# A change to a kernel

A Trainium2 kernel in raw Bass. Each change is traced through the code before it is run; then its result is given, and at the end why.

## The kernel

This version passes the check below. Parts that the changes do not touch are left out, as marked.

~~~python
from contextlib import ExitStack
import concourse.bass as bass
from concourse import mybir
ALU = mybir.AluOpType
ACT = mybir.ActivationFunctionType
AX = mybir.AxisListType
F32 = mybir.dt.float32
BF16 = mybir.dt.bfloat16
FP16 = mybir.dt.float16
I32 = mybir.dt.int32
F32R = mybir.dt.float32r
P = 128
ROUND = 1.5 * 2.0 ** 23
# ... lines 14 to 17 left out
class Count:
    def __init__(self, sem):
        self.sem, self.value = sem, 0
    def up(self, by=1):
        self.value += by
        return self.sem, by
    def now(self):
        return self.sem, self.value
def over(ap, axis, n):
    shape = list(ap.shape)
    shape.insert(axis, n)
    return ap.unsqueeze(axis).broadcast_to(shape)
# ... lines 30 to 33 left out
def build(nc, ins, out):
    N, D = ins["x"].shape
    E = ins["src"].shape[0]
    HEADS, C = ins["L0_gnn_att"].shape
    F = ins["L0_gnn_W1"].shape[1]
    LAYERS = ins["L1_gnn_W"].shape[0]
    NB = -(-N // P)
    NP = NB * P
    LAST = N - (NB - 1) * P
    KC = D // P
    FC = F // P
    EP = 125
    EJ = E // EP
    LOW = 32
    HIGH = NP // LOW
    HPB = P // LOW
    PACK = 2048
    PAIR = 2 * P
    NG = (E + NB * (PAIR - 1)) // PAIR
    NC = 2 * NG
    SG = P // HEADS
    SK = NC // SG
    RUN = SK * P
# ... lines 57 to 60 left out
    SPLITS = 2
    TW = D + HEADS
    ZRING = 2
    QUAD = 2 * PAIR
# ... lines 65 to 76 stand in the diff
        def sb(name, shape, dt=F32):
            return ctx.enter_context(nc.sbuf_tensor(name, shape, dt))
        left_table = nc.dram_tensor("left_table", (NP, TW), F32, kind="Internal").ap()
        bank = ctx.enter_context(nc.psum_tensor("bank", [P, 8, 512], F32))
# ... lines 81 to 83 left out
        iota = sb("iota", [P, max(NC, EJ)])
        minus_own = sb("minus_own", [P, 1])
        is_head = sb("is_head", [P, HEADS])
        is_run = sb("is_run", [P, SG])
# ... lines 88 to 112 left out
        SIZE = (nc.sbuf_usable_end - arena_at) // 32 * 8
        arena = sb("arena", [P, SIZE])
        class Plan:
            def __init__(self, at, end=SIZE, base=arena):
                self.at, self.end, self.base = at, end, base
            def room(self, words):
                assert self.at + words <= self.end, (self.at, words, self.end)
                self.at += words
                return self.at - words
            def take(self, *shape, dt=F32):
                size = 1
                for n in shape:
                    size *= n
                words = size if dt in (F32, I32) else -(-size // 2)
                at = self.room(words)
                ap = self.base[:, at:at + words]
                if dt is not F32:
                    ap = ap.bitcast(dt)
                if len(shape) > 1:
                    names = " ".join(f"a{i}" for i in range(len(shape)))
                    ap = ap.rearrange(f"p ({names}) -> p {names}", **{f"a{i}": n for i, n in enumerate(shape)})
                return ap
            def rounded(self, name, *shape):
                size = 1
                for n in shape:
                    size *= n
                at = self.room(size)
                t = nc.alloc_sbuf_tensor_at(name, [P, *shape], F32R, offset=arena_at + 4 * at)
                return t[(slice(None),) * (1 + len(shape))]
        W1_AT = SIZE - KC * F
# ... lines 143 to 148 left out
        src_of = plan.take(NC, dt=I32)
        src_low = plan.take(NC)
        code = plan.take(NC)
        key = plan.take(NC)
# ... lines 153 to 158 left out
        plan = Plan(0, W1_AT - EARLY)
        xr_hi, xr_lo = plan.rounded("xr_hi", NB, D), plan.rounded("xr_lo", NB, D)
        linear = plan.rounded("linear", NB, 2, HEADS)
        after_right = plan.at
        w_left = plan.take(KC, D)
        w_right = plan.take(KC, D)
        trans = [plan.take(KC, P) for _ in range(3)]
        wa = plan.take(2, KC, HEADS)
        att_linear = plan.take(D)
        tile = [plan.take(TW) for _ in range(4)]
        scratch = plan.take(NG * (NB - 1) + NG + 4 * NC)
        ranked = Plan(W1_AT).take(HIGH * EJ)
        in_counts = lambda: Plan(0, NB * NP, counts[:, :, :].rearrange("p b n -> p (b n)"))
        sort = in_counts()
        digit = sort.take(EJ, dt=BF16)
        digits = sort.take(HIGH, EJ, dt=BF16)
# ... lines 175 to 193 stand in the diff
        rows_y = [plan.take(2, D) for _ in range(2)]
        gap_t = plan.take(QUAD)
        hot_t = [plan.rounded(f"hot_t{i}", QUAD) for i in range(2)]
        score = plan.take(NC, HEADS)
        plan = in_counts()
        key_rows = plan.take(SK, P)
# ... lines 200 to 203 left out
        ends = plan.take(4 * SG)
        small = plan.take(9 * SG)
        carry_rows = plan.take(2 * SG)
# ... lines 207 to 217 left out
        hot = [plan.take(P) for _ in range(4)]
# ... lines 219 to 255 left out
        rows3 = [plan.take(D) for _ in range(2)]
        PAD_FROM = LAST // 32 * 32
        R0 = slice(0, EP)
        H8 = slice(0, HEADS)
        edge_view = lambda ap: ap.rearrange("(p j) -> p j", j=EJ)
# ... lines 261 to 263 left out
        at = 0
        for name, n in (("L0_gnn_ln1_g", KC), ("L0_gnn_ln1_b", KC), ("L0_gnn_ln2_g", KC), ("L0_gnn_ln2_b", KC),
                        ("L1_gnn_ln_g", KC * LAYERS), ("L1_gnn_ln_b", KC * LAYERS), ("L0_gnn_b1", FC)):
            vectors[name] = at
            vector_rows.append((name, at, n))
            at += n
        assert at == VECTORS
        column = lambda name, k: columns[:, vectors[name] + k:vectors[name] + k + 1]
# ... lines 272 to 278 stand in the diff
            for _ in range(steps):
                next(program, None)
        def beside(program, steps, j):
            advance(program, (j + 1) * steps // EJ - j * steps // EJ)
# ... lines 283 to 297 left out
        d_again = [sem(f"again{i}_in") for i in range(DEPTH)]
        d_w2 = [sem(f"w2_{i}_in") for i in range(len(W2_PARTS) - 1)]
        d_x2, d_layer_w, d_layer_b, d_out = sem("x_again_in"), sem("layer_w_in"), sem("layer_b_in"), sem("rows_out")
        vo, ao, to, go = count("vector_order"), count("scalar_order"), count("tensor_order"), count("gpsimd_order")
# ... lines 302 to 309 stand in the diff
        att_split, att_weighted, att_folded = count("att_split"), count("att_weighted"), count("att_folded")
        right_hi, right_split = count("right_hi"), count("right_split")
        twice_normed, biased = count("twice_normed"), count("biased")
        x_turned, trans_ready, projected, tile_ready = count("x_turned"), count("trans_ready"), count("projected"), count("tile_ready")
        slots_ready, keys_laid, keys_turned, keys_copied = count("slots_ready"), count("keys_laid"), count("keys_turned"), count("keys_copied")
        halves_ready, z_primed, local_spread, hot_t_ready = count("halves_ready"), count("z_primed"), count("local_spread"), count("hot_t_ready")
        seeded, rows_added, rows_weighted, pair_scored = count("seeded"), count("rows_added"), count("rows_weighted"), count("pair_scored")
        sources_kept, linear_added, targets_kept = count("sources_kept"), count("linear_added"), count("targets_kept")
        scores_laid, scores_turned, ends_laid, ends_summed = count("scores_laid"), count("scores_turned"), count("ends_laid"), count("ends_summed")
        carries_laid, carries_spread, shifted_down, exp_ready = count("carries_laid"), count("carries_spread"), count("shifted_down"), count("exp_ready")
        exp_turned, agg_zero, weights_ready = count("exp_turned"), count("agg_zero"), count("weights_ready")
        message, hot_ready, tile_summed, sums_added = count("message"), count("hot_ready"), count("tile_summed"), count("sums_added")
        edge_hots, pair_counted, counts_copied, counts_apart = count("edge_hots"), count("pair_counted"), count("counts_copied"), count("counts_apart")
        in_degree, den_ready, att_added, att_added_pool = count("in_degree"), count("den_ready"), count("att_added"), count("att_added_pool")
        normed, rows_turned, rows_moved, rows_hi, rows_lo, rest_added = count("normed"), count("rows_turned"), count("rows_moved"), count("rows_hi"), count("rows_lo"), count("rest_added")
# ... lines 325 to 332 left out
        def sync(s):
            s.dma_start(src_in[R0, :], edge_view(ins["src"])).then_inc(d_edges, 16)
            s.dma_start(dst_in[R0, :], edge_view(ins["dst"])).then_inc(d_edges, 16)
            s.dma_start(x_in[:, 0:NB - 1, :], ins["x"][0:(NB - 1) * P, :].rearrange("(b p) d -> p b d", p=P)).then_inc(d_x, 16)
            s.wait_ge(padded.sem, 1)
            s.dma_start(x_in[0:LAST, NB - 1, :], ins["x"][(NB - 1) * P:N, :]).then_inc(d_x, 16)
            for name, at, n in vector_rows:
                src = ins[name]
                if len(src.shape) == 2:
                    src = src.rearrange("l d -> (l d)")
                s.dma_start(columns_in[at:at + n, :], src.rearrange("(k p) -> k p", p=P)).then_inc(d_vectors, 16)
# ... lines 344 to 348 left out
            for b in range(NB):
                s.wait_ge(tile_ready.sem, 2 * b + 1)
# ... lines 351 to 357 left out
            s.wait_ge(tile_summed.sem, NC)
# ... lines 359 to 389 left out
        def gpsimd(g):
            g.memset(x_in[PAD_FROM:P, NB - 1, :], 0.0).then_inc(*padded.up())
            g.wait_ge(*padded.now())
            g.iota(digits[:, DIGITS_BY_VECTOR:LOW, :], [[1, LOW - DIGITS_BY_VECTOR], [0, EJ]], base=DIGITS_BY_VECTOR, channel_multiplier=0,
                   allow_small_or_imprecise_dtypes=True).then_inc(*digits_low.up())
# ... lines 395 to 397 left out
            g.affine_select(out=ident[:, :], in_=ident[:, :], compare_op=ALU.not_equal, fill=1.0,
                            base=0, pattern=[[-1, P]], channel_multiplier=1)
            g.affine_select(out=earlier, in_=ones[:, :], compare_op=ALU.is_ge, fill=0.0,
                            base=-1, pattern=[[1, P]], channel_multiplier=-1)
            g.iota(iota[:, :], [[1, max(NC, EJ)]], base=0, channel_multiplier=0, allow_small_or_imprecise_dtypes=True)
# ... lines 403 to 408 stand in the diff
            g.wait_ge(d_w, 32)
            g.wait_ge(att_split.sem, 1)
            for p, w in zip(products, (w_left, w_right)):
                g.tensor_tensor(p.rearrange("p (k n) -> p k n", n=D), w, over(att_linear, 1, KC), ALU.mult).then_inc(*att_weighted.up())
            g.wait_ge(d_bias, 32)
            def split_right(b):
                g.wait_ge(right_hi.sem, b + 1)
                g.tensor_tensor(xr_lo[:, b, :], tile[2 * (b % 2) + 1][:, 0:D], as_float(xr_hi[:, b, :]), ALU.subtract)
                g.tensor_tensor(linear[:, b, 1, :], tile[2 * (b % 2) + 1][:, D:TW], as_float(linear[:, b, 0, :]), ALU.subtract).then_inc(*right_split.up())
            steps_done = 0
            for b in range(NB):
                g.wait_ge(twice_normed.sem, b + 1)
                g.tensor_tensor(state[:, b, :], state[:, b, :], gat_bias, ALU.add).then_inc(*biased.up())
                if b % TWO == TWO - 1:
# ... lines 423 to 440 stand in the diff
                    g.indirect_dma_start(out=gathered[n % DEPTH][:, i, :], out_offset=None, in_=left_table,
                                         in_offset=bass.IndirectOffsetOnAxis(ap=src_of[:, c:c + 1], axis=0)).then_inc(landed[n % DEPTH], 16)
            g.wait_ge(slots_ready.sem, 1)
# ... lines 444 to 456 left out
            for b in range(GROUP, NB):
                a3 = agg[:, b, :].rearrange("p (h c) -> p h c", c=C)
                g.tensor_tensor(a3, a3, over(agg_den[:, b, 0:HEADS], 2, C), ALU.mult).then_inc(*go.up())
# ... lines 460 to 471 left out
            for b in range(NB - 1, 0, -1):
                own_columns, before = counts[:, :, b * P:(b + 1) * P], counts[:, :, (b - 1) * P:b * P]
                g.tensor_tensor(own_columns, own_columns, before, ALU.subtract).then_inc(*counts_apart.up())
# ... lines 475 to 482 left out
        def tensor(t):
            def turn(rows_ap, psum, done):
                for k in range(KC):
                    ins_ = t.transpose(bank[:, psum, k * P:(k + 1) * P], rows_ap[:, k * P:(k + 1) * P], ident[:, :])
                ins_.then_inc(*done.up())
            def projections():
# ... lines 489 to 497 left out
                for b in range(NB):
# ... lines 499 to 501 left out
                    for side, w in enumerate((w_left, w_right)):
                        t.wait_ge(trans_ready.sem, b + 1)
                        t.wait_ge(d_w, 32)
                        if b:
                            t.wait_ge(tile_ready.sem, 2 * (b - 1) + side + 1)
# ... lines 507 to 510 left out
                        t.wait_ge(att_folded.sem, 2)
                        for k in range(KC):
                            ins_ = t.matmul(bank[:, 4 + side, 0:HEADS], trans[b % 3][:, k, :], wa[:, side, k, :], start=(k == 0), stop=(k == KC - 1))
                        ins_.then_inc(*projected.up())
# ... lines 515 to 527 stand in the diff
                t.matmul(bank[R0, 6, 0:radix], ones[R0, R0], shifted[R0, 0:radix], start=True, stop=False)
                t.matmul(bank[R0, 6, 0:radix], earlier[R0, R0], per_digit[R0, 0:radix], start=False, stop=True).then_inc(*digit_starts.up())
            t.wait_ge(constants.sem, 1)
            t.wait_ge(d_vectors, 16 * len(vector_rows))
            t.transpose(bank[:, 7, 0:VECTORS], columns_in[0:VECTORS, :], ident[0:VECTORS, 0:VECTORS]).then_inc(*vectors_turned.up())
            projecting = projections()
            digit_sums(LOW)
            advance(projecting, sum(NORM_STEPS) + LOW_STEPS)
            pick(0, EP, EJ, lambda j: beside(projecting, COLUMN_STEPS, j))
            advance(projecting, HIGH_STEPS)
            digit_sums(HIGH)
            t.wait_ge(base_ready.sem, 1)
            t.wait_ge(columns_ready.sem, 1)
            t.matmul(bank[:, 7, 0:HIGH], ones[R0, :], total[R0, 0:HIGH], start=True, stop=True).then_inc(*block_sums.up())
            advance(projecting, PLACE_STEPS)
            pick(1, P, NC, lambda j: None)
            t.wait_ge(keys_laid.sem, 1)
            for k in range(SK):
                ins_ = t.transpose(flat[:, k * P:(k + 1) * P], key_rows[:, k, :], ident[:, :])
            ins_.then_inc(*keys_turned.up())
            def spread_local(m):
                if m == 0:
                    t.wait_ge(halves_ready.sem, 1)
                if m >= 2:
                    t.wait_ge(hot_t_ready.sem, m - 1)
                for q in range(QUAD // P):
                    c = QUAD // P * m + q
                    ins_ = t.matmul(bank[:, 4 + m % 2, q * P:(q + 1) * P], local_half[:, c:c + 1].broadcast_to([P, P]), ident_half, start=True, stop=True)
                ins_.then_inc(*local_spread.up())
            def add_right(n):
                at = t.value_load(block_of[0:1, n:n + 1], min_val=0, max_val=NB - 1)
                t.wait_ge(hot_t_ready.sem, n // 2 + 1)
                t.wait_ge(seeded.sem, n + 1)
                for i in range(2):
                    mine = hot_t[n // 2 % 2][:, (n % 2 * 2 + i) * P:(n % 2 * 2 + i + 1) * P]
                    for part in (xr_hi, xr_lo):
                        ins_ = t.matmul(bank[:, 2 * (n % ZRING) + i, :], mine, part[:, bass.ds(at, 1), :].rearrange("p b n -> p (b n)"),
                                        start=False, stop=(part is xr_lo), skip_group_check=True)
                ins_.then_inc(*rows_added.up())
                for i in range(2):
# ... lines 568 to 572 left out
                    ins_ = t.matmul(bank[:, 6 + c // LINEAR_TILES % 2, at_column:at_column + 2 * HEADS], mine,
                                    linear[:, bass.ds(at, 1), :, :].rearrange("p b w h -> p (b w h)"), start=True, stop=True, skip_group_check=True)
                ins_.then_inc(*linear_added.up())
# ... lines 576 to 578 left out
            t.wait_ge(tile_ready.sem, 2 * NB)
            for k in range(2 * ZRING):
                ins_ = t.matmul(bank[:, k, :], iota_node[:, 0:P], iota_node[:, 0:512], start=True, stop=True)
            ins_.then_inc(*z_primed.up())
            t.wait_ge(right_split.sem, NB)
# ... lines 584 to 588 left out
            for k in range(SK):
                ins_ = t.transpose(flat[:, k * P:(k + 1) * P], score_rows[:, k, :], ident[:, :])
            ins_.then_inc(*scores_turned.up())
            t.wait_ge(ends_laid.sem, 1)
            t.matmul(bank[H8, 6, 0:4 * SG], is_head[:, :], ends, start=True, stop=True).then_inc(*ends_summed.up())
            t.wait_ge(carries_laid.sem, 1)
            t.matmul(bank[:, 6, 128:128 + 2 * SG], to_rows[:, :], carry_rows[H8, :], start=True, stop=True).then_inc(*carries_spread.up())
            t.wait_ge(exp_ready.sem, 1)
            for k in range(SK):
                ins_ = t.transpose(flat[:, k * P:(k + 1) * P], turned[:, k * P:(k + 1) * P], ident[:, :])
            ins_.then_inc(*exp_turned.up())
            for n in range(NG):
# ... lines 601 to 607 left out
                for i in range(2):
# ... lines 609 to 613 left out
                    t.matmul(bank[:, SUMS + n % 2, 0:HEADS + 1], hot[c % 4], weights[:, c, :], start=(i == 0), stop=(i == 1)).then_inc(*tile_summed.up())
                if n:
                    t.wait_ge(counts_copied.sem, n)
                for i in range(2):
                    c = 2 * n + i
                    t.wait_ge(edge_hots.sem, c + 1)
                    for at in range(0, NP, 512):
                        end = min(NP, at + 512)
                        ins_ = t.matmul(flat[:, COUNT_AT + at:COUNT_AT + end], low_hot[c % 4], code_hot[c % 4][:, at:end],
                                        start=(c == 0), stop=(c == NC - 1), skip_group_check=True)
                    if i:
                        ins_.then_inc(*pair_counted.up())
# ... lines 626 to 646 left out
            def hidden_product(n):
# ... lines 648 to 654 left out
                for i, (a, b, k) in enumerate(terms):
                    ins_ = t.matmul(bank[:, s, 0:cols], a[:, k, :], b[:, k, 0:cols], start=(i == 0), stop=(i == len(terms) - 1))
                ins_.then_inc(*hidden_done.up())
            def output_product(n):
# ... lines 659 to 661 left out
                for q, b in enumerate(blocks_of(g0)):
                    rows = rows_in(b)
                    if f == 0 and g0:
                        t.wait_ge(output_added.sem, g0 - GROUP + q + 1)
                    for i, (a, w) in enumerate(three((hidden_hi[s], hidden_lo[s]), (w2_hi[s], w2_lo[s]))):
                        ins_ = t.matmul(bank[0:rows, 2 + q, :], a[:, q * P:q * P + rows], w, start=(f == 0 and i == 0), stop=(f == FC - 1 and i == 2))
                ins_.then_inc(*output_done.up())
# ... lines 669 to 687 left out
            def project_of(i, b):
# ... lines 689 to 694 left out
                for n, (a, w, k) in enumerate(terms):
                    ins_ = t.matmul(bank[:, 6 + s, :], a[:, k, :], w[:, k, :], start=(n == 0), stop=(n == len(terms) - 1))
                ins_.then_inc(*conv_projected.up())
# ... lines 698 to 700 left out
            def convolutions(exact):
                def aggregate(i, b, first, end):
# ... lines 703 to 708 left out
                    for s in range(first, end):
                        t.wait_ge(hw_ready.sem, i * NB + s + 1)
                        for part in (hw_hi, hw_lo):
# ... lines 712 to 714 left out
                            ins_ = t.matmul(bank[0:n, r % SUMS3, :], lhs, rhs, start=(s == 0 and part is hw_hi), stop=(s == NB - 1 and part is hw_lo))
                    if end == NB:
                        ins_.then_inc(*aggregated.up())
# ... lines 718 to 766 left out
        def scalar(a):
# ... lines 768 to 772 left out
            def move_turned(dest, psum, gain, offset):
                for k in range(KC):
                    ins_ = a.activation(dest[:, k, :], bank[:, psum, k * P:(k + 1) * P], ACT.Identity,
                                        bias=column(offset[0], offset[1] + k), scale=column(gain[0], gain[1] + k))
                return ins_
            def one_hot(out_ap, gap_ap, iota_ap, minus_ap):
                a.activation(gap_ap, iota_ap, ACT.Abs, bias=minus_ap).then_inc(*ao.up())
                a.wait_ge(*ao.now())
                return a.activation(out_ap, gap_ap, ACT.Relu, bias=ones[0:iota_ap.shape[0], 0:1], scale=-1.0)
            def projections():
# ... lines 783 to 789 left out
                for b in range(NB):
# ... lines 791 to 793 left out
                    for side in range(2):
# ... lines 795 to 800 left out
                        if b >= 2 and side == 1:
                            a.wait_ge(right_split.sem, b - 1)
                        a.activation(tile[n % 4][:, 0:D], bank[:, 2 + side, :], ACT.Copy)
                        a.activation(tile[n % 4][:, D:TW], bank[:, 4 + side, 0:HEADS], ACT.Copy).then_inc(*tile_ready.up())
                        if side:
                            a.wait_ge(*tile_ready.now())
# ... lines 807 to 821 stand in the diff
                a.activation(x_scale[:, nth, blocks], x_moments[:, nth, blocks, 1], ACT.Sqrt, bias=eps[:, :]).then_inc(*x_rooted[nth].up())
            def x_norm(nth, g):
                a.wait_ge(x_scaled[nth].sem, g + 1)
                for b in range(g * TWO, (g + 1) * TWO):
                    scale, shift = x_scale[:, nth, b:b + 1], x_shift[:, nth, b:b + 1]
                    if nth == 0:
# ... lines 828 to 833 left out
            projecting = projections()
            for t in range(NG2 + 3):
# ... lines 836 to 838 left out
                    x_norm(0, t - 1)
                if 0 <= t - 2 < NG2:
                    x_root(1, t - 2)
                if 0 <= t - 3 < NG2:
# ... lines 843 to 852 stand in the diff
                a.activation(gap_t, bank[:, 4 + m % 2, :], ACT.Abs, bias=minus_own[:, :]).then_inc(*ao.up())
                if m >= 2:
                    a.wait_ge(rows_added.sem, 2 * (m - 1))
# ... lines 856 to 859 left out
            def seed(n):
                at = 2 * (n % ZRING)
# ... lines 862 to 866 left out
                a.activation(bank[:, at:at + 2, :], gathered[n % DEPTH][:, :, 0:D], ACT.Copy).then_inc(*seeded.up())
# ... lines 868 to 882 left out
            def hot_of(c):
                if c >= 4:
                    a.wait_ge(tile_summed.sem, c - 3)
                one_hot(hot[c % 4], gap[c % 4], iota[:, 0:P], minus_local[:, c:c + 1]).then_inc(*hot_ready.up())
            def copy_counts(n):
                at = a.value_load(block_of[0:1, n:n + 1], min_val=0, max_val=NB - 1)
# ... lines 889 to 891 left out
                a.activation(counts[:, :, bass.ds(at * P, P)], flat[:, COUNT_AT:COUNT_AT + NP].rearrange("p (b n) -> p b n", n=P), ACT.Copy).then_inc(*counts_copied.up())
# ... lines 893 to 1063 left out
        def vector(v):
            def averages(rows_ap):
                k = averaged.value
                v.bn_stats(stat[:, k % SLOTS, :], rows_ap).then_inc(*vo.up())
                v.wait_ge(*vo.now())
                v.bn_aggr(moments[:, k % SLOTS, :], stat[:, k % SLOTS, :]).then_inc(*averaged.up())
                return k
            def normalise(k, out_ap, rows_ap):
                v.wait_ge(rooted.sem, k + 1)
# ... lines 1073 to 1087 stand in the diff
                s3 = by_digit(running, radix)
                v.wait_ge((digits_high if radix == HIGH else digits_low).sem, 1)
                v.wait_ge(*vo.now())
                v.tensor_tensor(by_digit(match, radix), over(digit[R0, :], 1, radix), digits[R0, 0:radix, :], ALU.is_equal).then_inc(*vo.up())
                v.wait_ge(*vo.now())
                v.tensor_tensor_scan(running[R0, 0:radix * EJ], match[R0, 0:radix * EJ], match[R0, 0:radix * EJ], 0.0, ALU.add, ALU.max).then_inc(*vo.up())
                v.memset(shifted[R0, 0:1], 0.0).then_inc(*vo.up())
                v.wait_ge(*vo.now())
                v.tensor_copy(total[R0, 0:radix], s3[:, :, EJ - 1]).then_inc(*vo.up())
                v.tensor_copy(shifted[R0, 1:radix], s3[:, 0:radix - 1, EJ - 1]).then_inc(*vo.up())
                v.wait_ge(*vo.now())
                v.tensor_tensor(per_digit[R0, 0:radix], total[R0, 0:radix], shifted[R0, 0:radix], ALU.subtract).then_inc(*digit_counts.up())
            def start_digits(radix):
                v.wait_ge(*digit_counts.now())
                v.wait_ge(digit_starts.sem, digit_counts.value)
                return v.scalar_tensor_tensor(base_of[R0, 0:radix], bank[R0, 6, 0:radix], -1.0, shifted[R0, 0:radix], ALU.add, ALU.subtract)
            def place_edges(radix, by):
                r3 = by_digit(ranked, radix)
                v.wait_ge(*vo.now())
                v.tensor_tensor(r3, by_digit(running, radix), over(base_of[R0, 0:radix], 2, EJ), ALU.add).then_inc(*vo.up())
                v.wait_ge(*vo.now())
                v.tensor_tensor(r3, r3, by_digit(match, radix), ALU.mult).then_inc(*vo.up())
                v.wait_ge(*vo.now())
                v.tensor_reduce(place[R0, :], r3.rearrange("p k j -> p j k"), AX.X, ALU.add).then_inc(*vo.up())
                if radix == HIGH:
                    v.wait_ge(constants.sem, 1)
                    v.tensor_reduce(is_head[:, :], ident[:, :].rearrange("p (g h) -> p h g", h=HEADS), AX.X, ALU.add)
                    v.tensor_reduce(is_run[:, :], ident[:, :].rearrange("p (g h) -> p g h", h=HEADS), AX.X, ALU.add)
# ... lines 1116 to 1132 stand in the diff
                        v.wait_ge(once_normed.sem, b + 1)
                    elif b == 0:
                        v.wait_ge(d_x, 32)
                    v.bn_stats(stat[:, b, :], (state if nth else x_in)[:, b, :]).then_inc(*vo.up())
                v.wait_ge(*vo.now())
                for b in range(g * TWO, (g + 1) * TWO):
                    ins_ = v.bn_aggr(x_moments[:, nth, b, :], stat[:, b, :])
                ins_.then_inc(*x_averaged[nth].up())
            def x_rows_scale(nth, g):
                blocks = slice(g * TWO, (g + 1) * TWO)
                v.wait_ge(x_rooted[nth].sem, g + 1)
                v.reciprocal(x_scale[:, nth, blocks], x_scale[:, nth, blocks]).then_inc(*vo.up())
                v.wait_ge(*vo.now())
                v.scalar_tensor_tensor(x_shift[:, nth, blocks], x_moments[:, nth, blocks, 0], -1.0, x_scale[:, nth, blocks], ALU.mult, ALU.mult).then_inc(*x_scaled[nth].up())
            def before_projections():
                v.wait_ge(d_wide, 16)
                v.tensor_scalar(att_relu, att_linear, 1.0 - SLOPE, None, ALU.mult).then_inc(*vo.up())
                v.wait_ge(*vo.now())
                v.tensor_scalar(att_linear, att_linear, SLOPE, None, ALU.mult).then_inc(*att_split.up())
# ... lines 1152 to 1164 left out
            def pad_blocks():
                v.wait_ge(block_sums.sem, 1)
                v.tensor_copy(block_end, bank[:, 7, 0:HIGH].rearrange("p (b q) -> p b q", q=HPB)[:, :, HPB - 1]).then_inc(*vo.up())
                v.memset(block_before[:, 0:1], 0.0).then_inc(*vo.up())
                v.wait_ge(*vo.now())
                v.tensor_copy(block_before[:, 1:NB], block_end[:, 0:NB - 1]).then_inc(*vo.up())
                v.wait_ge(*vo.now())
                v.tensor_tensor(block_n, block_end, block_before, ALU.subtract).then_inc(*vo.up())
# ... lines 1173 to 1179 stand in the diff
                v.tensor_tensor(pair_at, pair_end, pairs, ALU.subtract).then_inc(*vo.up())
                v.wait_ge(*vo.now())
                v.scalar_tensor_tensor(shift, pair_at, float(PAIR), block_before, ALU.mult, ALU.subtract).then_inc(*vo.up())
                v.wait_ge(*vo.now())
                b3 = base_of[R0, 0:HIGH].rearrange("p (b q) -> p b q", q=HPB)
                v.tensor_tensor(b3, b3, over(shift[R0, :], 2, HPB), ALU.add).then_inc(*vo.up())
                p3 = passed.rearrange("p (g b) -> p g b", b=NB - 1)
                v.tensor_tensor(p3, over(pair_at[:, 1:NB], 1, NG), over(iota[:, 0:NG], 2, NB - 1), ALU.is_le).then_inc(*vo.up())
                v.wait_ge(*vo.now())
                v.tensor_reduce(block_f, p3, AX.X, ALU.add).then_inc(*vo.up())
                v.wait_ge(*vo.now())
                v.tensor_copy(block_of[:, :], block_f[0:1, :]).then_inc(*vo.up())
# ... lines 1192 to 1231 stand in the diff
            v.scalar_tensor_tensor(local[:, :].rearrange("p (g i) -> p g i", i=2), over(block_f, 2, 2), -float(P),
                                   key[:, :].rearrange("p (g i) -> p g i", i=2), ALU.mult, ALU.add).then_inc(*vo.up())
            v.wait_ge(*vo.now())
            v.tensor_scalar(local[:, :], local[:, :], -1.0, None, ALU.add).then_inc(*vo.up())
            v.wait_ge(*vo.now())
            v.tensor_copy(local_half, local[:, :]).then_inc(*halves_ready.up())
            v.tensor_scalar(minus_local, local, -1.0, None, ALU.mult).then_inc(*vo.up())
            v.scalar_tensor_tensor(code[:, :], code[:, :], float(P), local[:, :], ALU.mult, ALU.add).then_inc(*slots_ready.up())
            v.wait_ge(*slots_ready.now())
            v.tensor_copy(key_rows.rearrange("p k (g h) -> p k g h", h=HEADS), over(key.rearrange("p (g k) -> p k g", k=SK), 3, HEADS)).then_inc(*keys_laid.up())
# ... lines 1242 to 1247 left out
            v.tensor_scalar(reset[:, 1:RUN], reset[:, 1:RUN], FAR, None, ALU.mult).then_inc(*vo.up())
            first_of_run, last_of_run = turned_key[:, 0:1], turned_key[:, RUN - 1:RUN]
            v.tensor_scalar(not_first, turned_key, first_of_run, FAR, ALU.not_equal, ALU.mult).then_inc(*vo.up())
            v.tensor_scalar(not_last, turned_key, last_of_run, FAR, ALU.not_equal, ALU.mult).then_inc(*vo.up())
# ... lines 1252 to 1257 left out
            for n in range(NG):
                at, y = 2 * (n % ZRING), rows_y[n % 2]
                sc = score[:, 2 * n:2 * n + 2, :].rearrange("p i h -> p (i h)")
                v.wait_ge(rows_added.sem, n + 1)
                v.scalar_tensor_tensor(y, bank[:, at:at + 2, :], 0.0, over(att_relu, 1, 2), ALU.max, ALU.mult).then_inc(*rows_weighted.up())
# ... lines 1263 to 1269 left out
            v.wait_ge(targets_kept.sem, -(-NC // LINEAR_TILES))
# ... lines 1271 to 1274 left out
            v.tensor_copy(score_rows.rearrange("p k (g h) -> p k g h", h=HEADS), score.rearrange("p (g k) h -> p k g h", k=SK)).then_inc(*scores_laid.up())
# ... lines 1276 to 1288 left out
            v.tensor_copy(small[H8, 0:4 * SG], bank[H8, 6, 0:4 * SG]).then_inc(*vo.up())
            v.memset(small[H8, 4 * SG:7 * SG], 0.0).then_inc(*vo.up())
            v.memset(carry_rows[H8, :], FAR).then_inc(*vo.up())
            v.wait_ge(*vo.now())
            for dest, one, other in ((wall[:, 1:SG], last_key[:, 1:SG], last_key[:, 0:SG - 1]),
# ... lines 1294 to 1297 left out
                v.tensor_scalar(dest, dest, FAR, None, ALU.mult).then_inc(*vo.up())
# ... lines 1299 to 1302 left out
            v.tensor_tensor(carry_f[:, 1:SG], chain_f[:, 0:SG - 1], over_f[:, 1:SG], ALU.add).then_inc(*vo.up())
            v.tensor_tensor(carry_b[:, 0:SG - 1], chain_b[:, 1:SG], over_f[:, 1:SG], ALU.add).then_inc(*carries_laid.up())
            c3 = ends[:, 0:2 * SG].rearrange("p (w g) -> p w g", w=2)
            v.wait_ge(carries_spread.sem, 1)
            v.tensor_tensor(c3, bank[:, 6, 128:128 + 2 * SG].rearrange("p (w g) -> p w g", w=2), over(is_run[:, :], 1, 2), ALU.mult).then_inc(*vo.up())
# ... lines 1308 to 1315 left out
            v.tensor_tensor(turned, turned, ahead_max, ALU.subtract).then_inc(*shifted_down.up())
# ... lines 1317 to 1320 left out
            v.tensor_copy(weights[:, :, 0:HEADS].rearrange("p (g k) h -> p k g h", k=SK),
                          flat[:, 0:RUN].rearrange("p (k g h) -> p k g h", g=SG, h=HEADS)).then_inc(*weights_ready.up())
            v.wait_ge(*weights_ready.now())
            def add_sums(n):
                s0 = n % SUMS
                at = block_number(n)
# ... lines 1327 to 1335 left out
            for n in range(NG):
# ... lines 1337 to 1340 left out
                v.tensor_tensor(w.rearrange("p i (h c) -> p i h c", c=C), gathered[s][:, :, 0:D].rearrange("p i (h c) -> p i h c", c=C),
                                over(weights[:, 2 * n:2 * n + 2, 0:HEADS], 3, C), ALU.mult).then_inc(*message.up())
                for c in (2 * n, 2 * n + 1):
# ... lines 1344 to 1346 left out
                    v.tensor_scalar(code_hot[c % 4], iota_node, code[:, c:c + 1], None, ALU.is_equal).then_inc(*edge_hots.up())
# ... lines 1348 to 1393 left out
            def degree_steps():
# ... lines 1395 to 1398 left out
                for b in range(NB):
                    ins_ = v.tensor_reduce(most[:, b:b + 1], counts[:, b, :], AX.X, ALU.max)
# ... lines 1401 to 1430 left out
            def add_output(g0):
                for q, b in enumerate(blocks_of(g0)):
                    rows = rows_in(b)
# ... lines 1434 to 1503 left out
            first = []
# ... lines 1505 to 1589 left out
~~~

## The check

Each version is built for the chip and then run in the instruction-level simulator with its race detector on. The run must end, and the outputs must be finite and agree with the reference within bounds. A version can fail by a data race, a semaphore race, a deadlock, NaN or inf, wrong values, a read of memory that it has not written, or a refusal by the build. The simulator fills memory that was never written with NaN and refuses most reads of bytes that still belong to an earlier tile.

## Change 1, to the kernel above

~~~diff
--- before.py
+++ after.py
@@ -65,12 +65,13 @@
     LINEAR_TILES = 512 // (2 * HEADS)
     COUNT_AT = 5 * 512
     W1_PARTS = 2 * KC
-    RING = 8
+    BATCH, QUARTET = 16, 4
+    BATCHES = EJ // BATCH
     VECTORS = KC * (4 + 2 * LAYERS) + FC
     TWO = 2
     NG2 = NB // TWO
     DIGITS_BY_VECTOR = LOW // 2
-    assert NB == 10 and E == EP * EJ and N < PACK and SG * SK == NC and NP % LOW == 0
+    assert NB == 10 and E == EP * EJ and EJ % BATCH == 0 and N <= 2048 and N < PACK and SG * SK == NC and NP % LOW == 0
     with ExitStack() as ctx:
         sem = lambda n: ctx.enter_context(nc.semaphore(n))
         count = lambda n: Count(sem(n))
@@ -175,19 +176,21 @@
         match = sort.take(HIGH * EJ, dt=BF16)
         running = sort.take(HIGH * EJ, dt=BF16)
         src_in, dst_in, digit_i = sort.take(EJ, dt=I32), sort.take(EJ, dt=I32), sort.take(EJ, dt=I32)
-        src_g, dst_g, packed, place, place_hi, place_lo, minus_row = [sort.take(EJ) for _ in range(7)]
+        place, quotient = sort.take(EJ), sort.take(EJ)
+        place_hi, place_lo, src_half, dst_half = [sort.take(EJ, dt=FP16) for _ in range(4)]
+        iota_four = sort.take(max(NC, EJ), QUARTET, dt=FP16)
         total, shifted, per_digit, base_of = [sort.take(HIGH) for _ in range(4)]
         block_end, block_before, block_n, pairs, pair_end, pair_at, shift = [sort.take(NB) for _ in range(7)]
         columns_in = sort.take(P)
         x_moments, x_scale, x_shift = sort.take(2, NB, 2), sort.take(2, NB), sort.take(2, NB)
-        rings = Plan(0, HIGH * EJ, ranked)
-        pick_row = [rings.take(P) for _ in range(RING)]
-        pick_col = [rings.take(max(NC, EJ)) for _ in range(RING)]
-        pick_gap = [rings.take(P) for _ in range(RING)]
+        rings = Plan(W1_AT)
+        pick_hot = rings.take(BATCH // QUARTET, P, QUARTET, dt=FP16)
+        pick_dst, pick_src = [[rings.take(BATCH // QUARTET, P, QUARTET, dt=FP16) for _ in range(2)] for _ in range(2)]
+        pick_col = [rings.take(BATCH // QUARTET, max(NC, EJ), QUARTET, dt=FP16) for _ in range(2)]
         products = [ranked[:, side * KC * D:(side + 1) * KC * D] for side in range(2)]
         late = Plan(0, NG * (NB - 1) + NG + 4 * NC, scratch)
         passed, block_f = late.take(NG * (NB - 1)), late.take(NG)
-        slots_i, part_i, high_i, low_i = [late.take(NC, dt=I32) for _ in range(4)]
+        high_i, low_i = [late.take(NC, dt=I32) for _ in range(2)]
         plan = Plan(after_right, W1_AT - EARLY)
         gathered = [plan.take(2, TW) for _ in range(DEPTH)]
         agg_at = plan.at
@@ -272,7 +275,7 @@
         rows_in = lambda b: min(P, N - b * P)
         STEPS = NB + NB * 2 * KC
         NORM_STEPS = [2, 4, 6, 6, 6]
-        LOW_STEPS, COLUMN_STEPS, HIGH_STEPS = 20, 6, 12
+        LOW_STEPS, COLUMN_STEPS, HIGH_STEPS = 20, 10, 12
         PLACE_STEPS = STEPS - sum(NORM_STEPS) - LOW_STEPS - COLUMN_STEPS - HIGH_STEPS
         SPLIT_FIRST = (sum(NORM_STEPS) + LOW_STEPS - 1) // (2 * KC + 1)
         def advance(program, steps):
@@ -302,8 +305,7 @@
         padded, constants, digits_low, digits_high = count("pad_zero"), count("constants"), count("digits_low"), count("digits_high")
         vectors_turned, columns_ready = count("vectors_turned"), count("columns_ready")
         digit_counts, digit_starts, base_ready, block_sums = count("digit_counts"), count("digit_starts"), count("base_ready"), count("block_sums")
-        placed, negated = count("placed"), count("negated")
-        hot_by_scalar, hot_by_pool, hot_columns, picked = count("hot_by_scalar"), count("hot_by_pool"), count("hot_columns"), count("picked")
+        hot_once, batch_hot, picked = count("hot_once"), count("batch_hot"), count("picked")
         x_averaged, x_rooted, x_scaled = ([count(f"{name}_{nth}") for nth in ("first", "second")] for name in ("x_averaged", "x_rooted", "x_scaled"))
         once_normed = count("once_normed")
         averaged, rooted = count("averaged"), count("rooted")
@@ -403,6 +405,7 @@
             g.memset(eps[:, :], LN_EPS)
             g.memset(zero[:, :], 0.0)
             g.iota(minus_own[:, :], [[0, 1]], base=0, channel_multiplier=-1, allow_small_or_imprecise_dtypes=True)
+            g.iota(iota_four, [[1, max(NC, EJ)], [0, QUARTET]], base=0, channel_multiplier=0, allow_small_or_imprecise_dtypes=True)
             g.iota(iota_node, [[1, NP]], base=0, channel_multiplier=0, allow_small_or_imprecise_dtypes=True).then_inc(*constants.up())
             g.iota(digits[:, LOW:HIGH, :], [[1, HIGH - LOW], [0, EJ]], base=LOW, channel_multiplier=0,
                    allow_small_or_imprecise_dtypes=True).then_inc(*digits_high.up())
@@ -423,18 +426,8 @@
                     steps_done += NORM_STEPS[b // TWO]
                 while right_split.value < (steps_done - 1) // (2 * KC + 1):
                     split_right(right_split.value)
-            def hot_rows(nth, out_rows, row):
-                g.wait_ge(placed.sem, nth + 1)
-                for j in range(1, EJ, 3):
-                    if j >= RING:
-                        g.wait_ge(picked.sem, nth * EJ + j - RING + 1)
-                    g.tensor_scalar(pick_row[j % RING][R0, 0:out_rows], iota[R0, 0:out_rows], row[R0, j:j + 1], None, ALU.is_equal).then_inc(*hot_by_pool.up())
-            while right_split.value < SPLIT_FIRST:
-                split_right(right_split.value)
-            hot_rows(0, EP, place_hi)
             while right_split.value < NB:
                 split_right(right_split.value)
-            hot_rows(1, P, place_lo)
             def gather(landed, n):
                 for i in range(2):
                     c = 2 * n + i
@@ -515,13 +508,14 @@
                         yield
             def pick(nth, out_rows, width, between):
                 for j in range(EJ):
-                    i = j % RING
-                    if j % 3 == 0:
-                        t.wait_ge(hot_by_scalar.sem, nth * ((EJ + 2) // 3) + j // 3 + 1)
-                    if j % 3 == 1:
-                        t.wait_ge(hot_by_pool.sem, nth * ((EJ + 1) // 3) + j // 3 + 1)
-                    t.wait_ge(hot_columns.sem, nth * EJ + j + 1)
-                    t.matmul(bank[0:out_rows, 6, 0:width], pick_row[i][R0, 0:out_rows], pick_col[i][R0, 0:width], start=(j == 0), stop=(j == EJ - 1)).then_inc(*picked.up())
+                    n, at = nth * BATCHES + j // BATCH, (j % BATCH // QUARTET, j % QUARTET)
+                    if j % BATCH == 0:
+                        t.wait_ge(batch_hot.sem, n + 1)
+                    for psum, rows in ((6, pick_dst), (7, pick_src)):
+                        ins_ = t.matmul(bank[0:out_rows, psum, 0:width], rows[n % 2][R0, at[0], 0:out_rows, at[1]], pick_col[n % 2][R0, at[0], 0:width, at[1]],
+                                        start=(j == 0), stop=(j == EJ - 1))
+                    if j % BATCH == BATCH - 1:
+                        ins_.then_inc(*picked.up())
                     between(j)
             def digit_sums(radix):
                 t.wait_ge(digit_counts.sem, 1 + (radix == HIGH))
@@ -807,15 +801,6 @@
                             a.activation(xr_hi[:, b, :], tile[n % 4][:, 0:D], ACT.Copy)
                             a.activation(linear[:, b, 0, :], tile[n % 4][:, D:TW], ACT.Copy).then_inc(*right_hi.up())
                         yield
-            def hot_rows(nth, out_rows, row, between):
-                for j in range(EJ):
-                    if j % 3 == 0:
-                        i = j % RING
-                        a.wait_ge(negated.sem, nth + 1)
-                        if j >= RING:
-                            a.wait_ge(picked.sem, nth * EJ + j - RING + 1)
-                        one_hot(pick_row[i][R0, 0:out_rows], pick_gap[i][R0, 0:out_rows], iota[R0, 0:out_rows], minus_row[R0, j:j + 1]).then_inc(*hot_by_scalar.up())
-                    between(j)
             def x_root(nth, g):
                 blocks = slice(g * TWO, (g + 1) * TWO)
                 a.wait_ge(x_averaged[nth].sem, g + 1)
@@ -843,10 +828,6 @@
                     x_norm(1, t - 3)
                     advance(projecting, NORM_STEPS[t - 3])
             advance(projecting, LOW_STEPS)
-            hot_rows(0, EP, place_hi, lambda j: beside(projecting, COLUMN_STEPS, j))
-            advance(projecting, HIGH_STEPS)
-            advance(projecting, PLACE_STEPS)
-            hot_rows(1, P, place_lo, lambda j: None)
             advance(projecting, STEPS)
             def target_hots(m):
                 a.wait_ge(local_spread.sem, m + 1)
@@ -1073,15 +1054,10 @@
                 v.reciprocal(rstd[:, k % SLOTS, :], deviation[:, k % SLOTS, :]).then_inc(*vo.up())
                 v.wait_ge(*vo.now())
                 return v.tensor_scalar(out_ap, rows_ap, moments[:, k % SLOTS, 0:1], rstd[:, k % SLOTS, :], ALU.subtract, ALU.mult)
-            def divide(quotient, value, by, remainder):
-                v.tensor_scalar(quotient, value, 1.0 / by, -(by - 1) / 2.0 / by, ALU.mult, ALU.add).then_inc(*vo.up())
-                v.wait_ge(*vo.now())
-                ins_ = v.tensor_scalar(quotient, quotient, ROUND, ROUND, ALU.add, ALU.subtract)
-                if remainder is None:
-                    return ins_
-                ins_.then_inc(*vo.up())
-                v.wait_ge(*vo.now())
-                return v.scalar_tensor_tensor(remainder, quotient, -float(by), value, ALU.mult, ALU.add)
+            def divide(result, raw, value, by):
+                v.tensor_scalar(raw, value, 1.0 / by, -(by - 1) / 2.0 / by, ALU.mult, ALU.add).then_inc(*vo.up())
+                v.wait_ge(*vo.now())
+                return v.tensor_scalar(result, raw, ROUND, ROUND, ALU.add, ALU.subtract)
             def by_digit(ap, radix):
                 return ap[R0, 0:radix * EJ].rearrange("p (k j) -> p k j", j=EJ)
             def count_digits(radix):
@@ -1116,17 +1092,23 @@
                     v.tensor_copy(ident_half, ident[:, :]).then_inc(*vo.up())
                     v.tensor_copy(to_rows[:, :].rearrange("q (g h) -> q g h", h=HEADS), over(ident[0:HEADS, 0:HEADS], 1, SG))
                 v.wait_ge(*vo.now())
-                divide(place_hi[R0, :], place[R0, :], by, place_lo[R0, :]).then_inc(*placed.up())
-            def hot_cols(nth, out_rows, width, row, col):
-                v.wait_ge(*placed.now())
-                v.tensor_scalar(minus_row[R0, :], row[R0, :], -1.0, None, ALU.mult).then_inc(*negated.up())
-                for j in range(EJ):
-                    i = j % RING
-                    if j >= RING:
-                        v.wait_ge(picked.sem, nth * EJ + j - RING + 1)
-                    if j % 3 == 2:
-                        v.tensor_scalar(pick_row[i][R0, 0:out_rows], iota[R0, 0:out_rows], row[R0, j:j + 1], None, ALU.is_equal)
-                    v.tensor_scalar(pick_col[i][R0, 0:width], iota[R0, 0:width], col[R0, j:j + 1], packed[R0, j:j + 1], ALU.is_equal, ALU.mult).then_inc(*hot_columns.up())
+                divide(place_hi[R0, :], quotient[R0, :], place[R0, :], by).then_inc(*vo.up())
+                v.wait_ge(*vo.now())
+                v.scalar_tensor_tensor(place_lo[R0, :], place_hi[R0, :], -float(by), place[R0, :], ALU.mult, ALU.add).then_inc(*vo.up())
+            def hot_batches(nth, out_rows, width, row, col):
+                by_four = lambda ap, n, m: over(ap[R0, n % BATCHES * BATCH:(n % BATCHES + 1) * BATCH].rearrange("p (g q) -> p g q", q=QUARTET), 2, m)
+                numbers = lambda m: over(iota_four[R0, 0:m, :], 1, BATCH // QUARTET)
+                v.wait_ge(*vo.now())
+                v.wait_ge(constants.sem, 1)
+                for n in range(nth * BATCHES, (nth + 1) * BATCHES):
+                    hot, dst, src = pick_hot[R0, :, 0:out_rows, :], pick_dst[n % 2][R0, :, 0:out_rows, :], pick_src[n % 2][R0, :, 0:out_rows, :]
+                    v.tensor_tensor(hot, numbers(out_rows), by_four(row, n, out_rows), ALU.is_equal).then_inc(*hot_once.up())
+                    if n >= 2:
+                        v.wait_ge(picked.sem, n - 1)
+                    v.tensor_tensor(pick_col[n % 2][R0, :, 0:width, :], numbers(width), by_four(col, n, width), ALU.is_equal)
+                    v.wait_ge(*hot_once.now())
+                    v.tensor_tensor(dst, hot, by_four(dst_half, n, out_rows), ALU.mult)
+                    v.tensor_tensor(src, hot, by_four(src_half, n, out_rows), ALU.mult).then_inc(*batch_hot.up())
             def x_average(nth, g):
                 for b in range(g * TWO, (g + 1) * TWO):
                     if nth:
@@ -1173,7 +1155,7 @@
                 v.wait_ge(*vo.now())
                 v.tensor_scalar(block_n, block_n, 1.0, float(PAIR - 1), ALU.max, ALU.add).then_inc(*vo.up())
                 v.wait_ge(*vo.now())
-                divide(pairs, block_n, PAIR, None).then_inc(*vo.up())
+                divide(pairs, pairs, block_n, PAIR).then_inc(*vo.up())
                 v.wait_ge(*vo.now())
                 v.tensor_tensor_scan(pair_end, pairs, pairs, 0.0, ALU.add, ALU.max).then_inc(*vo.up())
                 v.wait_ge(*vo.now())
@@ -1192,40 +1174,35 @@
             for k in range(DIGITS_BY_VECTOR):
                 v.memset(digits[:, k, :], float(k)).then_inc(*vo.up())
             v.wait_ge(d_edges, 32)
-            v.tensor_copy(src_g[R0, :], src_in[R0, :]).then_inc(*vo.up())
-            v.tensor_copy(dst_g[R0, :], dst_in[R0, :]).then_inc(*vo.up())
             v.tensor_scalar(digit_i[R0, :], dst_in[R0, :], LOW - 1, None, ALU.bitwise_and).then_inc(*vo.up())
-            v.wait_ge(*vo.now())
-            v.scalar_tensor_tensor(packed[R0, :], dst_g[R0, :], float(PACK), src_g[R0, :], ALU.mult, ALU.add).then_inc(*vo.up())
+            v.tensor_copy(src_half[R0, :], src_in[R0, :]).then_inc(*vo.up())
+            v.tensor_copy(dst_half[R0, :], dst_in[R0, :]).then_inc(*vo.up())
+            v.wait_ge(*vo.now())
             v.tensor_copy(digit[R0, :], digit_i[R0, :]).then_inc(*vo.up())
             count_digits(LOW)
             before_projections()
             start_digits(LOW).then_inc(*vo.up())
             place_edges(LOW, EJ)
-            hot_cols(0, EP, EJ, place_hi, place_lo)
-            v.wait_ge(picked.sem, EJ)
-            v.tensor_copy(packed[R0, :], bank[R0, 6, 0:EJ]).then_inc(*vo.up())
-            v.wait_ge(*vo.now())
-            v.tensor_copy(digit_i[R0, :], packed[R0, :]).then_inc(*vo.up())
-            v.wait_ge(*vo.now())
-            v.tensor_scalar(digit_i[R0, :], digit_i[R0, :], (PACK * LOW).bit_length() - 1, None, ALU.arith_shift_right).then_inc(*vo.up())
+            hot_batches(0, EP, EJ, place_hi, place_lo)
+            v.wait_ge(picked.sem, BATCHES)
+            v.tensor_copy(digit_i[R0, :], bank[R0, 6, 0:EJ]).then_inc(*vo.up())
+            v.tensor_scalar(dst_half[R0, :], bank[R0, 6, 0:EJ], 1.0, None, ALU.add).then_inc(*vo.up())
+            v.wait_ge(*vo.now())
+            v.tensor_scalar(digit_i[R0, :], digit_i[R0, :], LOW.bit_length() - 1, None, ALU.arith_shift_right).then_inc(*vo.up())
+            v.tensor_copy(src_half[R0, :], bank[R0, 7, 0:EJ]).then_inc(*vo.up())
             v.wait_ge(*vo.now())
             v.tensor_copy(digit[R0, :], digit_i[R0, :]).then_inc(*vo.up())
-            v.tensor_scalar(packed[R0, :], packed[R0, :], float(PACK), None, ALU.add).then_inc(*vo.up())
             count_digits(HIGH)
             start_digits(HIGH).then_inc(*base_ready.up())
             pad_blocks()
             place_edges(HIGH, P)
-            hot_cols(1, P, NC, place_lo, place_hi)
-            v.wait_ge(picked.sem, 2 * EJ)
-            v.tensor_copy(slots_i, bank[:, 6, 0:NC]).then_inc(*vo.up())
-            v.wait_ge(*vo.now())
-            v.tensor_scalar(src_of[:, :], slots_i, PACK - 1, None, ALU.bitwise_and).then_inc(*vo.up())
-            v.tensor_scalar(part_i, slots_i, PACK.bit_length() - 1, None, ALU.arith_shift_right).then_inc(*vo.up())
+            hot_batches(1, P, NC, place_lo, place_hi)
+            v.wait_ge(picked.sem, 2 * BATCHES)
+            v.tensor_copy(src_of[:, :], bank[:, 7, 0:NC]).then_inc(*vo.up())
+            v.tensor_copy(key[:, :], bank[:, 6, 0:NC]).then_inc(*vo.up())
             v.wait_ge(*vo.now())
             v.tensor_scalar(high_i, src_of[:, :], P.bit_length() - 1, None, ALU.arith_shift_right).then_inc(*vo.up())
             v.tensor_scalar(low_i, src_of[:, :], P - 1, None, ALU.bitwise_and).then_inc(*vo.up())
-            v.tensor_copy(key[:, :], part_i).then_inc(*vo.up())
             v.wait_ge(*vo.now())
             v.tensor_copy(src_low[:, :], low_i).then_inc(*vo.up())
             v.tensor_copy(code[:, :], high_i).then_inc(*vo.up())
~~~

### Trace

1. Hunks in order.
 - Constants: `RING` goes; `BATCH, QUARTET = 16, 4` and `BATCHES` come, with two new asserts.
 - `sort`: packed buffers go; fp16 `place_hi`, `place_lo`, `src_half`, `dst_half`, `iota_four` come. `rings` becomes `Plan(W1_AT)` with `pick_hot`, `pick_dst`, `pick_src`, `pick_col`. `slots_i`, `part_i` go.
 - `COLUMN_STEPS` 6 to 10.
 - Semaphores: `placed`, `negated`, `hot_by_scalar`, `hot_by_pool`, `hot_columns` go; `hot_once`, `batch_hot` come.
 - GpSimd: an iota for `iota_four`; both `hot_rows` calls go.
 - Tensor: `pick` writes banks 6 and 7 and counts `picked` per batch.
 - Scalar: `hot_rows` and its two calls go.
 - Vector: `divide`, `place_edges`, `hot_batches`, `pad_blocks` and the main program are rewritten.

2. Sizes. `NB == 10` gives NP = 1280 and HIGH = 40. The copy of `bank[:, 2 + side, :]` (512 columns) into `tile[n % 4][:, 0:D]` gives D = 512, KC = 4. The two `products` need 2*4*512 = 4096 words of `ranked`, which has 40*EJ, so EJ ≥ 103, and with EJ % 16 == 0 EJ ≥ 112. `STEPS` = 10 + 80 = 90; PLACE_STEPS = 90-24-20-10-12 = 24, positive. HEADS and E are not printed; HEADS = 8 is suggested by `H8` and EJ = 160 fits: NG = 22550//256 = 88, NC = 176, SG = 16, SK = 11, exact.

3. Space at those sizes. In `sort`: 80 + 3*3200 + 480 + 320 + 320 + 352 + 160 + 70 + 128 + 80 = 11590 words against 12800. In `rings`: five hot buffers of 1024 words and two columns of 1408 make 7936 words. The room is KC*F; F is unprinted, and F = 2048 gives 8192, so the assert in `room` would hold. The W1 loads are on left-out lines.

4. Number formats. Are fp16 values exact? src and dst are below N ≤ 2048, dst+1 ≤ N, and places are at most a few hundred, all integers fp16 holds. `raw` stays fp32 in `quotient`, and ROUND works in fp32 internally. Key is dst+1 after `1.0, None, ALU.add`, and an empty slot gives 0, as the packed form did. `digit_i` shifts the unincremented dst by 5, the high digit. Values agree.

5. Operands. `numbers(m)` is [125,4,m,4]; `by_four` inserts m at axis 2, also [125,4,m,4]; the output matches. Four-dimensional operands with a broadcast already occur in the `message` product. Matmul operands step 4 elements along the free axis with partitions in dim 0, which is allowed. VectorE reads PSUM in one operand only and writes fp16 to SBUF.

6. `hot_batches` loop, BATCHES = 10. n=0: hot is written, no picked wait, columns, `hot_once` wait, dst, src, batch_hot = 1. n=2: waits picked ≥ 1, so batch 0's matmuls have finished before slot 0 is rewritten. n=10: waits picked ≥ 9, already met by `v.wait_ge(picked.sem, BATCHES)`. n=19: waits 18. Tensor waits n+1 and increments at the batch's last matmul, 20 in total, matching `2 * BATCHES`. `pick_hot` of the next batch is rewritten on the same FIFO engine that read it, and VectorE starts an op after the earlier one drains. No cycle appears.

7. `ranked` and `rings` overlap at W1_AT. `place_edges(HIGH)` writes `ranked` after picked ≥ 10; `hot_batches(1)` writes after `v.wait_ge(*vo.now())`, which covers the reduce into `place` and the `place_lo` write. `iota_four` is written before the op carrying `constants.up()` and read after `v.wait_ge(constants.sem, 1)`.

8. Bank 7. Does `pick(0)` overwrite the transposed vectors before they are copied out, since `t.wait_ge(columns_ready.sem, 1)` comes later? The copy is on left-out lines. If it is in `before_projections`, it precedes `batch_hot` on VectorE; if it is on ScalarE, the 44 projection steps have waited on `trans_ready`, after ScalarE work that uses the columns. No fault can be shown. The `block_sums` result is read in `pad_blocks` before `hot_batches(1)`.

9. Removed waits. `hot_by_scalar` also tied TensorE to ScalarE. Formerly ScalarE ran `advance(projecting, PLACE_STEPS)`, ending its projection copies, before `hot_rows(1, ...)`, and `pick(1)` waited on those increments. So every ScalarE read of banks 2 to 5 in the projections preceded anything after `pick(1)`. Now `pick(1)` waits on `batch_hot`, from VectorE alone.

10. What TensorE writes next: `t.wait_ge(keys_laid.sem, 1)`, then transposes into `flat[:, k * P:(k + 1) * P]` for k < SK. With SK = 11, k = 8..10 land at columns 1024..1407, bank 2. Bank 2 holds block 9's left projection, read by `a.activation(tile[n % 4][:, 0:D], bank[:, 2 + side, :], ACT.Copy)` at n = 18, which raises `tile_ready` to 19.

11. Does any remaining wait order that read? At b = 9, side 1, TensorE waits `tile_ready` ≥ 2*8+1+1 = 18, covering n = 17 only. `trans_ready` ≥ 10 comes before the n = 18 copy. `t.wait_ge(tile_ready.sem, 2 * NB)` stands after the key transposes. `keys_laid` comes from VectorE, whose printed waits from `hot_batches(1)` on are `vo`, `constants`, `picked`, `hot_once`, `slots_ready`; none depends on ScalarE's last copies. GpSimd's `right_split` follows them but VectorE does not wait on it there. Nothing closes it.

12. The dependence on size: bank 2 is touched when SK ≥ 9. With HEADS = 8, EJ = 128, 144, 160 give SK = 9, 10, 11; EJ = 112 gives 8 and would escape through banks 0 and 1. The Trainium skill's PSUM page says the hardware neither arbitrates nor stalls two engines on one bank and quadrant, so an unordered TensorE write against a ScalarE read is a real hazard.

13. Other removed waits: GpSimd loses its `placed` and `picked` waits; its later gathers still wait `slots_ready`. The remaining projection steps on ScalarE need TensorE and `right_split`, both of which proceed.

14. Weighing: arithmetic, batch counts and space hold up. The lost ScalarE-to-TensorE order before the key transposes is the fault likely met first, an unordered access pair on PSUM bank 2. The doubt is the unprinted size and left-out lines. The forecast is a data race.

Verdict before the run: it fails with a data race (chance of passing: 24 in 100).

### Result

The version failed with a data race.

~~~text
RaceCondition: Single-core race (core 0)
WRITE(arena) without proper synchronization with prior op READ(arena) which is DVE instruction #101, but this WRITE is only synchronized with DVE instructions through #98.
Prior Instruction I-247 : DVE TensorTensor out=[dt.float16@arena_set+57344:[[67584, 125], [512, 4], [1, 500]]] in=[dt.float16@arena_set+51200:[[67584, 125], [512, 4], [1, 500]], dt.float16@counts_set+21280:[[25600, 125], [4, 4], [0, 125], [1, 4]]] op=AluOpType.mult  update:S[batch_hot]++1
Current Instruction I-248 : DVE TensorTensor out=[dt.float16@arena_set+51200:[[67584, 125], [512, 4], [1, 500]]] in=[dt.float16@counts_set+21600:[[25600, 125], [0, 4], [1, 500]], dt.float16@counts_set+20976:[[25600, 125], [4, 4], [0, 125], [1, 4]]] op=AluOpType.is_equal  update:S[hot_once]++1
~~~

## Trying a fix

I-247, DVE #101, reads `pick_hot` at arena offset 51200 for `src` and raises `batch_hot`; I-248 rewrites it as the next `hot`. The offsets 21280 and 20976 place them in batches 0 and 1. The last own-engine wait, `hot_once`, covers only #98; columns, `dst` and `src` are #99 to #101. The added loop over one `pick_hot` set this off, and step 6 wrongly trusted draining. A wait for `batch_hot` covers both multiplications. A second buffer would need 8960 words, but 33792 - 25600 leaves 8192. The offsets also give EJ = 160, so SK is likely 11. The same slip, reuse without a wait on the reader, then stands at the key transposes, as steps 9 to 11 found: bank 2 needs `tile_ready` first.

~~~diff
--- before.py
+++ after.py
@@ -537,4 +537,5 @@
             pick(1, P, NC, lambda j: None)
             t.wait_ge(keys_laid.sem, 1)
+            t.wait_ge(tile_ready.sem, 2 * NB)
             for k in range(SK):
                 ins_ = t.transpose(flat[:, k * P:(k + 1) * P], key_rows[:, k, :], ident[:, :])
@@ -1110,4 +1111,5 @@
                     v.tensor_tensor(dst, hot, by_four(dst_half, n, out_rows), ALU.mult)
                     v.tensor_tensor(src, hot, by_four(src_half, n, out_rows), ALU.mult).then_inc(*batch_hot.up())
+                    v.wait_ge(*batch_hot.now())
             def x_average(nth, g):
                 for b in range(g * TWO, (g + 1) * TWO):
~~~

Each batch now ends only when `src`, and `dst` before it, have finished reading `pick_hot`, so the next `hot` write is ordered. The counts stay at 20 for `batch_hot` and `picked`. The wait for 20 on `tile_ready` needs the projections already issued and `right_split`, neither of which needs the keys, so no cycle arises. No space is added. The remaining risk is an order lost with the old semaphores on left-out lines, chiefly around bank 7 or reused SBUF. Chance of passing: 77 in 100.

The patched version passed the check.

The pass confirms that waiting on `batch_hot` before the next `hot` write satisfies the detector; the patched version was not run on a chip. This cures the fault that the message reports. The `tile_ready` wait was not tested alone, so that fault is not proven, and lines left out of the projections could bear on it; 19 would cover bank 2's last copy.

## Why change 1 failed

In the check, order of issue on VectorE does not order a rewrite by one compute instruction after an earlier one's read; the message itself shows this rule. Before the change, each `pick_row` slot was rewritten only after a `picked` wait on the matmul that read it. On a chip the harm is not established by this run: the Trainium skill's VectorE page lets an instruction that is not held start before the pipe empties, and the stale values it reports come from a read that follows a write with no semaphore between them.

The trace in hindsight. The trace forecast the right kind of failure by a wrong cause: steps 9 to 12 decided it with TensorE's key transposes against ScalarE's bank 2 copy, while the message names two VectorE accesses.

Step 6 is false where it says "VectorE starts an op after the earlier one drains". The VectorE page lets an op that is not held start earlier, and the check demands a wait or an explicit drain; with this sentence the trace dismissed the real fault.

The printed offsets settle step 2's choice of EJ and step 3's room for `rings`, which is the 8192 words assumed there.

The second fault was never shown by a run. By the printed waits it is likely real. EJ = 160 gives NC = 176, and the assert `SG * SK == NC` with `SG = P // HEADS` then admits no HEADS below 8, so SK is at least 11 and the key transposes reach bank 2. The patched version closes it before the transposes. Step 8 rested on left-out lines.

To carry over. When a loop gains an intermediate buffer that later trips reuse, find the semaphore wait, direct or through other engines, or the explicit drain that orders its last read before its rewrite, even when both are VectorE instructions.
